# A change to a kernel

A Trainium2 kernel in raw Bass. Each change is traced through the code before it is run; then its result is given, and at the end why.

## The inputs

From the reference program:

~~~python
kernel_name = 'mk_adj_ffn_d1_adj_r2_1cf44f'
~~~

The reference program's inputs, by name, type and shape:

~~~text
x: float32 [32, 256, 128]
adj: float32 [256, 256]
L0_gnn_W_lin: float32 [128, 128]
L0_gnn_W_val: float32 [128, 128]
L0_gnn_a: float32 [4, 32]
L0_gnn_W_out: float32 [128, 128]
L0_gnn_src: int32 [256]
L0_gnn_dst: int32 [256]
L0_ffn_Wr: float32 [128, 8]
L0_ffn_br: float32 [8]
L0_ffn_W1: float32 [8, 128, 256]
L0_ffn_b1: float32 [8, 256]
L0_ffn_W2: float32 [8, 256, 128]
L0_ffn_b2: float32 [8, 128]
L0_ffn_gamma: float32 [128]
L0_ffn_beta: float32 [128]
~~~

## The kernel

This version passes the check below. Parts that the changes do not touch are left out, as marked.

~~~python
import concourse.bass as bass
from concourse import mybir
from contextlib import ExitStack
def gnn_moe_program(nc, x, adj, nets, a_row, router, w1, w2, edges_row, edges_col, br, biases, gamma, beta, out):
    f32 = mybir.dt.float32
    f32r = mybir.dt.float32r
    i32 = mybir.dt.int32
    u32 = mybir.dt.uint32
    ALU = mybir.AluOpType
    ACT = mybir.ActivationFunctionType
    AX = mybir.AxisListType
    ACTIVATION, VECTOR = mybir.EngineType.Activation, mybir.EngineType.DVE
    P = 128
    B, N, D = x.shape
    C = N // P
    E = edges_row.shape[1]
    K = E // P
    H = 4
    DH = D // H
    X = br.shape[0]
    F = w1.shape[1] // X
    FC = F // P
    EW = F
    assert EW == FC * D
    TOP = 2
    ROWS = B * H
    G = 2
    NP = B // G
    T = G * C
    CAPACITY = float(-(-B * N * 5 // 4 // X))
    SLOPE = 0.2
    LN_EPS = 1e-5
    LOG_EPS = 1e-8
    LOW = -1e30
    ctx = ExitStack()
    with ctx:
        def sb(name, shape, dt=f32):
            return ctx.enter_context(nc.sbuf_tensor(name, shape, dt))
        def sem(name):
            return ctx.enter_context(nc.semaphore(name))
# ... lines 41 to 52 left out
        a_sb = sb("a_sb", [P, D])
# ... lines 54 to 69 left out
        before = sb("before", [P, K * E])
# ... lines 71 to 93 left out
        z_lo = sb("z_lo", [P, 2 * T * D], f32r)
        gathered = sb("gathered", [P, 2 * G * 2 * E])
        q_low = sb("q_low", [P, 2 * G * E])
        act_q = sb("act_q", [P, 2 * G * E])
        av = sb("av", [P, 2 * G * K * D])
        target_hot, adj_pick = av[:, 0:K * N], av[:, K * N:2 * K * N]
        yT = sb("yT", [P, 2 * G * N])
        u = sb("u", [P, 2 * T * D])
        weighed = u
        logits_e = sb("logits_e", [P, K * ROWS])
        scan = sb("scan", [ROWS, E])
# ... lines 105 to 116 left out
        expertT = sb("expertT", [X, (TOP + 1) * B])
        weight_bc = sb("weight_bc", [P, B * 2 * TOP])
        offsets_i = sb("offsets_i", [P, B * TOP], i32)
        b1_sel = sb("b1_sel", [P, FC * TOP * B])
        b2_mix = sb("b2_mix", [P, B])
        w1_sel = sb("w1_sel", [P, 2 * G * TOP * 2 * EW], f32r)
        w2_sel = gathered
        hT = sb("hT", [P, 2 * G * TOP * FC * N])
        sT = yT
        w1_sb = hT
        uT_hi, uT_lo = z_hi, z_lo
        centred = q_low
        psum = ctx.enter_context(nc.psum_tensor("psum", [P, 8 * 512], f32))
        banks = [psum[:, n * 512:(n + 1) * 512] for n in range(8)]
        XCH = 8
        s_edges, s_nets, s_adj, s_route_in, s_w1_in, s_w2_in = (sem(n) for n in (
            "s_edges", "s_nets", "s_adj", "s_route_in", "s_w1_in", "s_w2_in"))
        s_x = [sem(f"s_x_in{n}") for n in range(XCH)]
        s_const, s_ident, s_prep, s_prep_pe, s_sorted, s_hots, s_adj_pe, s_adj_dve, s_log = (
            sem(n) for n in ("s_const", "s_ident", "s_prep", "s_prep_pe", "s_sorted", "s_hots",
                             "s_adj_pe", "s_adj_dve", "s_log"))
        s_same, s_mm, s_z_act, s_shift1, s_weighed, s_mult = (sem(n) for n in (
            "s_same", "s_mm", "s_z_act", "s_shift1", "s_weighed", "s_mult"))
        s_stats, s_mv, s_ve, s_rstd, s_z, s_zhi, s_zlo, s_G, s_gt, s_vp, s_vs, s_lr, s_e = (
            sem(n) for n in ("s_stats", "s_mv", "s_ve", "s_rstd", "s_z", "s_zhi", "s_zlo", "s_G", "s_gt",
                             "s_vp", "s_vs", "s_lr", "s_e"))
        s_sm, s_sm_pe, s_sm_act = sem("s_sm"), sem("s_sm_pe"), sem("s_sm_act")
        s_av, s_y, s_ys, s_o, s_x1, s_shift, s_u_dve, s_u_act, s_t, s_ut = (
            sem(n) for n in ("s_av", "s_y", "s_ys", "s_o", "s_x1", "s_shift", "s_u_dve", "s_u_act", "s_t", "s_ut"))
        s_rt, s_rt_pe, s_rt_act = sem("s_rt"), sem("s_rt_pe"), sem("s_rt_act")
        s_w1_hi, s_w1_lo, s_uhi, s_ulo, s_xb = (sem(n) for n in ("s_w1_hi", "s_w1_lo", "s_uhi", "s_ulo", "s_xb"))
        s_w1, s_w2, s_h, s_gelu, s_f, s_s, s_tr, s_c, s_res, s_out = (
            sem(n) for n in ("s_w1", "s_w2", "s_h", "s_gelu", "s_f", "s_s", "s_tr", "s_c", "s_res", "s_out"))
        block = ctx.enter_context(nc.Block())
        def live(n):
            return not isinstance(n, int) or 0 <= n < NP
        def turns(eng, lag, turn, first=0):
            head = max(lag + lag % 2, 2)
            for i in range(first, head):
                turn(i, i % 2)
            with eng.Fori(head // 2, NP // 2) as j:
                turn(2 * j, 0)
                turn(2 * j + 1, 1)
            for i in range(NP, NP + lag):
                turn(i, i % 2)
        def cut(t, b, width, at=0, n=None):
            return t[:, bass.ds(b * width + at, width if n is None else n)]
        def load_offsets(engine, first, graphs=G):
            _, values = nc.values_load_multi_w_load_instructions(
                offsets_i[0:1, bass.ds(first * TOP, graphs * TOP)], engines=[engine], min_val=0, max_val=(X - 1) * EW,
                skip_runtime_bounds_check_because="the offsets are clamped to the table where they are computed")
            return values
        W_LIN, W_VAL, W_OUT = (nets_sb[:, n * D:(n + 1) * D] for n in range(3))
        def layer_norm_scale(pool, n, s, done):
            var = cut(mean_var, s, 2 * T).rearrange("p (t k) -> p t k", k=2)[:, :, 1]
            nc.gpsimd.tensor_tensor(cut(var_eps, s, T), var, ln_eps[:, :], ALU.add).then_inc(s_ve, 1)
            pool.wait_ge(s_ve, done + n + 1)
            nc.gpsimd.tensor_tensor(cut(rstd, s, T), cut(var_eps, s, T), minus_half[:, :],
                                    ALU.pow).then_inc(s_rstd, 1)
        def layer_norm_shift(pool, n, s, done, shift_done):
            mean = cut(mean_var, s, 2 * T).rearrange("p (t k) -> p t k", k=2)[:, :, 0]
            nc.gpsimd.tensor_tensor(cut(minus_mean, s, T), mean, minus_one[:, :], ALU.mult).then_inc(s_mm, 1)
            layer_norm_scale(pool, n, s, done)
            pool.wait_ge(s_rstd, done + n + 1)
            nc.gpsimd.tensor_tensor(cut(shift, s, T), cut(minus_mean, s, T), cut(rstd, s, T),
                                    ALU.mult).then_inc(shift_done, 1)
        def statistics(src, s):
            for t in range(T):
                last = nc.vector.bn_stats(cut(stats, s, T * 6, t * 6, 6), src[:, t * D:(t + 1) * D])
            last.then_inc(s_stats, 1)
        def means(s):
            for t in range(T):
                last = nc.vector.bn_aggr(cut(mean_var, s, T * 2, t * 2, 2), cut(stats, s, T * 6, t * 6, 6))
            last.then_inc(s_mv, 1)
        def normed(dst, src, s, slots, done):
            for t in slots:
                last = nc.vector.tensor_scalar(dst[:, t * D:(t + 1) * D], src[:, t * D:(t + 1) * D],
                                               cut(mean_var, s, 2 * T, 2 * t, 1), cut(rstd, s, T, t, 1),
                                               ALU.subtract, ALU.mult)
            last.then_inc(done, 1)
        @block.sync
        def _(sp):
            step = B // XCH
            def load_x(n):
                sp.dma_start(x_sb[:, n * step * C * D:(n + 1) * step * C * D]
                             .rearrange("p (b k) -> p b k", b=step),
                             x[n * step:(n + 1) * step].rearrange("b (p c) d -> p b (c d)", p=P)
                             ).then_inc(s_x[n], 16)
# ... lines 205 to 207 left out
            sp.dma_start(nets_sb[:], nets).then_inc(s_nets, 16)
            sp.dma_start(a_sb[:], a_row.partition_broadcast(P)).then_inc(s_nets, 16)
            sp.dma_start(adj_sb[:].rearrange("p (c m) -> p c m", c=C),
                         adj.rearrange("(p c) m -> p c m", p=P)).then_inc(s_adj, 16)
# ... lines 212 to 219 left out
            sp.dma_start(w2_sb[:], w2).then_inc(s_w2_in, 16)
            with sp.Fori(0, NP) as n:
                sp.wait_ge(s_res, n + 1)
                sp.dma_start(out[bass.ds(n * G, G)].rearrange("b (p c) d -> p b (c d)", p=P),
                             cut(x_sb, n, T * D).rearrange("p (b k) -> p b k", b=G)).then_inc(s_out, 16)
            sp.wait_ge(s_out, 16 * NP)
        @block.gpsimd
        def _(pool):
            nc.gpsimd.iota(count_row[:], [[1, N]], base=0, channel_multiplier=0,
                           allow_small_or_imprecise_dtypes=True).then_inc(s_const, 1)
            nc.gpsimd.iota(edge_col[:], [[P, K]], base=0, channel_multiplier=1,
                           allow_small_or_imprecise_dtypes=True).then_inc(s_const, 1)
            nc.gpsimd.iota(node_col[:], [[1, C]], base=0, channel_multiplier=C,
                           allow_small_or_imprecise_dtypes=True).then_inc(s_const, 1)
            nc.gpsimd.iota(node_row[:].rearrange("p (c n) -> p c n", c=C), [[1, C], [C, P]], base=0,
                           channel_multiplier=0, allow_small_or_imprecise_dtypes=True).then_inc(s_const, 1)
            nc.gpsimd.memset(log_eps[:], LOG_EPS).then_inc(s_const, 1)
            nc.gpsimd.memset(same[:], 0.0).then_inc(s_const, 1)
            nc.gpsimd.memset(ones[:], 1.0).then_inc(s_const, 1)
            nc.gpsimd.memset(minus_half[:], -0.5).then_inc(s_const, 1)
            nc.gpsimd.memset(minus_one[:], -1.0).then_inc(s_const, 1)
            nc.gpsimd.memset(ln_eps[:], LN_EPS).then_inc(s_const, 1)
            nc.gpsimd.memset(ident[:], 0.0).then_inc(s_ident, 1)
            pool.wait_ge(s_ident, 1)
            nc.gpsimd.affine_select(out=ident[:], in_=ident[:], compare_op=ALU.not_equal, fill=1.0, base=0,
                                    pattern=[[-1, P]], channel_multiplier=1).then_inc(s_ident, 1)
            pool.wait_ge(s_const, 10)
            pool.wait_ge(s_nets, 32)
            def turn(i, r):
                if live(i - 1):
                    n, s = i - 1, (r + 1) % 2
                    pool.wait_ge(s_mv, n + 1)
                    layer_norm_shift(pool, n, s, 0, s_shift1)
                if live(i - 5):
                    n, s = i - 5, (r + 1) % 2
                    pool.wait_ge(s_lr, n + 1)
                    nc.gpsimd.tensor_tensor(
                        cut(weighed, s, G * K * D).rearrange("p (m d) -> p m d", d=D),
                        cut(act_q, s, G * K * D).rearrange("p (m d) -> p m d", d=D),
                        a_sb[:].unsqueeze(1).to_broadcast([P, G * K, D]), ALU.mult).then_inc(s_weighed, 1)
            turn(0, 0)
            turn(1, 1)
            pool.wait_ge(s_sorted, 2)
            turn(2, 0)
            for k in range(K):
                nc.gpsimd.tensor_scalar(cut(target_hot, k, N), count_row[:], sorted_col[:, 2 * k + 1:2 * k + 2],
                                        None, ALU.is_equal).then_inc(s_hots, 1)
            turn(3, 1)
            turns(pool, 5, turn, 4)
            pool.wait_ge(s_same, 1)
            nc.gpsimd.tensor_scalar(start_low[:], same[:, 0:E], -LOW, LOW, ALU.mult, ALU.add).then_inc(s_hots, 1)
            nc.gpsimd.tensor_scalar(is_last[:], same[:, 1:E + 1], -1.0, 1.0, ALU.mult,
                                    ALU.add).then_inc(s_hots, 1)
            for k in range(K):
                nc.gpsimd.tensor_scalar(cut(spread, k, N), node_row[:], sorted_col[:, 2 * k:2 * k + 1], None,
                                        ALU.is_equal).then_inc(s_hots, 1)
            pool.wait_ge(s_w1_hi, 1)
            nc.gpsimd.tensor_tensor(w1_parts[:, X * EW:2 * X * EW], w1_sb[:, 0:X * EW],
                                    w1_parts[:, 0:X * EW].bitcast(f32), ALU.subtract).then_inc(s_w1_lo, 1)
            def turn(n, s):
                pool.wait_ge(s_mv, NP + n + 1)
                if not isinstance(n, int) or n >= 2:
                    pool.wait_ge(s_u_act, n - 1)
                    pool.wait_ge(s_u_dve, n - 1)
                layer_norm_shift(pool, n, s, NP, s_shift)
            turns(pool, 0, turn)
            pool.wait_ge(s_route_in, 16 * 5)
            def turn(i, r):
                if live(i):
                    pool.wait_ge(s_uhi, i + 1)
                    nc.gpsimd.tensor_tensor(cut(uT_lo, r, G * N), cut(uT_sb, i, G * N),
                                            cut(uT_hi, r, G * N).bitcast(f32), ALU.subtract).then_inc(s_ulo, 1)
                if live(i - 4):
                    pool.wait_ge(s_mv, 2 * NP + i - 4 + 1)
                    layer_norm_scale(pool, i - 4, r, 2 * NP)
                if live(i):
                    pair = cut(x_sb, i, T * D).rearrange("p (t d) -> p t d", t=T)
                    nc.gpsimd.tensor_tensor(pair, pair, beta_sb[:].unsqueeze(1).to_broadcast([P, T, D]),
                                            ALU.add).then_inc(s_xb, 1)
            turns(pool, 4, turn)
        @block.scalar
        def _(act):
            nc.scalar.preload_act_table_set("natural_log_exp_and_others")
            act.wait_ge(s_prep_pe, 2)
            act.wait_ge(s_prep, PREP_GATHER)
            nc.scalar.copy(sorted_row[:], banks[6]).then_inc(s_sorted, 1)
            nc.scalar.copy(sorted_col[:], banks[7][:, 0:2 * K]).then_inc(s_sorted, 1)
            def turn(i, r):
                if live(i - 2):
                    n, s = i - 2, r
                    act.wait_ge(s_shift1, n + 1)
                    for t in range(C, T):
                        last = nc.scalar.activation(cut(z, s * T + t, D), cut(x_sb, n, T * D, t * D, D),
                                                    ACT.Identity, bias=cut(shift, s, T, t, 1),
                                                    scale=cut(rstd, s, T, t, 1))
                    last.then_inc(s_z_act, 1)
                    act.wait_ge(s_z_act, n + 1)
                    act.wait_ge(s_z, n + 1)
                    nc.scalar.copy(cut(z_hi, s, T * D), cut(z, s, T * D)).then_inc(s_zhi, 1)
                if live(i - 3):
                    n, s = i - 3, (r + 1) % 2
                    act.wait_ge(s_G, n + 1)
                    nc.scalar.copy(cut(gathered, s, G * 2 * E), psum[:, 2 * s * 512:(2 * s + G) * 512]
                                   ).then_inc(s_gt, 1)
                if live(i - 4):
                    n, s = i - 4, r
                    act.wait_ge(s_vp, n + 1)
                    nc.scalar.mul(cut(q_low, s, G * E), banks[4 + s], SLOPE)
                    nc.scalar.copy(cut(v_sb, n, G * K * D), banks[6 + s]).then_inc(s_vs, 1)
            turns(act, 4, turn)
            act.wait_ge(s_adj_dve, 2)
            nc.scalar.activation(log_adj[:], adj_edge[:], ACT.Ln, bias=log_eps[:]).then_inc(s_log, 1)
            act.wait_ge(s_sm, SM_SHIFTED)
            nc.scalar.activation(expo[:], shifted[:], ACT.Exp).then_inc(s_sm_act, 1)
            act.wait_ge(s_w1_in, 16)
            nc.scalar.copy(w1_parts[:, 0:X * EW], w1_sb[:, 0:X * EW]).then_inc(s_w1_hi, 1)
            def turn(i, r):
                if live(i - 2):
                    n, s = i - 2, r
                    act.wait_ge(s_y, n + 1)
                    nc.scalar.copy(cut(yT, s, G * N), banks[s]).then_inc(s_ys, 1)
                if live(i - 8):
                    n, s = i - 8, r
                    act.wait_ge(s_t, n + 1)
                    for g in range(G):
                        last = nc.scalar.activation(cut(uT_sb, n, G * N, g * N, N),
                                                    banks[4 + s][:, g * N:(g + 1) * N], ACT.Copy,
                                                    accum_out=cut(usum, n, G, g, 1))
                    last.then_inc(s_ut, 1)
                if live(i - 6):
                    n, s = i - 6, r
                    act.wait_ge(s_shift, n + 1)
                    if isinstance(i, int) and i >= NP:
                        act.wait_ge(s_t, n - 1)
                    for c in range(C):
                        t = C + c
                        last = nc.scalar.activation(cut(u, s * T + t, D), cut(x_sb, n, T * D, t * D, D),
                                                    ACT.Identity, bias=cut(shift, s, T, t, 1),
                                                    scale=cut(rstd, s, T, t, 1))
                    last.then_inc(s_u_act, 1)
            turns(act, 8, turn)
            for n, (at, src) in enumerate(((0, 1), (3, 7))):
                act.wait_ge(s_rt, (RT_MAX1, RT_MAX2)[n])
                nc.scalar.activation(route[:, (src + 2) * X:(src + 3) * X], route[:, src * X:(src + 1) * X],
                                     ACT.Exp, bias=small[:, at:at + 1],
                                     accum_out=small[:, at + 1:at + 2]).then_inc(s_rt_act, 1)
            act.wait_ge(s_rt, RT_DIFF)
            nc.scalar.activation(small[:, 8:9], small[:, 7:8], ACT.Exp).then_inc(s_rt_act, 1)
            nc.scalar.preload_act_table(ACT.Gelu)
            def split_u(n, s):
                nc.scalar.copy(cut(uT_hi, s, G * N), cut(uT_sb, n, G * N)).then_inc(s_uhi, 1)
            def choose_w1(s, g, offsets):
                for k in range(TOP):
                    chosen = w1_parts[:].rearrange("p (h e) -> p h e", h=2)[:, :, bass.ds(offsets[k], EW)]
                    last = nc.scalar.copy(cut(w1_sel, (s * G + g) * TOP + k, 2 * EW)
                                          .rearrange("p (h e) -> p h e", h=2), chosen)
                last.then_inc(s_w1, 1)
            for n in range(2):
                split_u(n, n)
            act.wait_ge(s_w1_lo, 1)
            act.wait_ge(s_rt, RT_OFFSETS)
            for m in range(G + 1):
                choose_w1(m // G, m % G, load_offsets(ACTIVATION, m, 1))
            act.wait_ge(s_rt, RT_B1)
            def turn(n, s):
                more = 2 if not isinstance(n, int) else min(NP - 1 - n, 2)
                if more:
                    offsets = load_offsets(ACTIVATION, n * G + G + 1, more)
                for g in range(G):
                    act.wait_ge(s_h, G * n + g + 1)
                    for k in range(TOP):
                        for c in range(FC):
                            last = nc.scalar.activation(
                                cut(hT, ((s * G + g) * TOP + k) * FC + c, N),
                                banks[2 * g + k][:, c * N:(c + 1) * N], ACT.Gelu,
                                bias=b1_sel[:, bass.ds(n * G + g + (c * TOP + k) * B, 1)])
                    last.then_inc(s_gelu, 1)
                    if g == 0 and more:
                        choose_w1((s + 1) % 2, 1, offsets[0:TOP])
                if more == 2:
                    choose_w1(s, 0, offsets[TOP:2 * TOP])
                    split_u(n + 2, s)
            for n in range(2):
                turn(n, n)
            with act.Fori(1, NP // 2 - 1) as j:
                turn(2 * j, 0)
                turn(2 * j + 1, 1)
            for n in range(NP - 2, NP):
                turn(n, n % 2)
        @block.vector
        def _(dve):
            prep = [0]
            def chain(ins, s, n, hold=True):
                n[0] += 1
                ins.then_inc(s, 1)
                if hold:
                    dve.wait_ge(s, n[0])
# ... lines 417 to 421 left out
            chain(nc.vector.scalar_tensor_tensor(out=key_row[:], in0=edges_row_i[:], scalar=float(E),
                                                 in1=count_row[:], op0=ALU.mult, op1=ALU.add),
                  s_prep, prep, False)
            chain(nc.vector.scalar_tensor_tensor(out=key_col[:], in0=edges_col_f[:, 0:K], scalar=float(E),
                                                 in1=edge_col[:], op0=ALU.mult, op1=ALU.add), s_prep, prep)
            for k in range(K):
                chain(nc.vector.tensor_scalar(cut(before, k, E), key_row[:], key_col[:, k:k + 1], None,
# ... lines 429 to 431 left out
            for k in range(K):
                for q in range(2):
                    chain(nc.vector.tensor_scalar(cut(placed, 2 * k + q, E), count_row[:], rank[:, k:k + 1],
                                                  edges_col_f[:, q * K + k:q * K + k + 1],
                                                  ALU.is_equal, ALU.mult), s_prep, prep, False)
            assert prep[0] == PREP_PLACED
            for k in range(K):
# ... lines 439 to 441 left out
            def turn(i, r):
                if isinstance(i, int) and i in (0, 2):
                    dve.wait_ge(s_x[i // 2], 16)
                if live(i - 1):
                    dve.wait_ge(s_stats, i)
                if live(i - 2):
                    n, s = i - 2, r
                    dve.wait_ge(s_rstd, n + 1)
                    normed(cut(z, s, T * D), cut(x_sb, n, T * D), s, range(C), s_z)
                if live(i - 1):
                    means((r + 1) % 2)
                if live(i):
                    statistics(cut(x_sb, i, T * D), r)
                if isinstance(i, int) and i == 2:
                    dve.wait_ge(s_sorted, 1)
                    for c in range(C):
                        chain(nc.vector.tensor_scalar(cut(source_of, c, E), cut(sorted_row, 0, E),
                                                      node_col[:, c:c + 1], None, ALU.is_equal),
                              s_prep, prep, False)
                    assert prep[0] == PREP_SOURCE
                if live(i - 2):
                    n, s = i - 2, r
                    dve.wait_ge(s_zhi, n + 1)
                    nc.vector.tensor_tensor(cut(z_lo, s, T * D), cut(z, s, T * D),
                                            cut(z_hi, s, T * D).bitcast(f32), ALU.subtract).then_inc(s_zlo, 1)
                if live(i - 5):
                    n, s = i - 5, (r + 1) % 2
                    dve.wait_ge(s_vs, n + 1)
                    nc.vector.tensor_tensor(cut(act_q, s, G * E), banks[4 + s], cut(q_low, s, G * E),
                                            ALU.max).then_inc(s_lr, 1)
                if live(i - 6):
                    n, s = i - 6, r
                    dve.wait_ge(s_weighed, n + 1)
                    nc.vector.tensor_reduce(cut(raw_logits, n, G * K * H),
                                            cut(weighed, s, G * K * D).rearrange("p (m d) -> p m d", d=DH),
                                            AX.X, ALU.add).then_inc(s_e, 1)
            for i in range(2):
                turn(i, i)
            dve.wait_ge(s_prep_pe, 1)
            for c in range(C):
                chain(nc.vector.tensor_scalar(cut(gather, 2 * c + 1, E), banks[6][:, E:2 * E],
                                              node_col[:, c:c + 1], None, ALU.is_equal),
                      s_prep, prep, c == C - 1)
            for c in range(C):
                chain(nc.vector.scalar_tensor_tensor(
                    out=cut(gather, 2 * c, E), in0=banks[6][:, 0:E], scalar=node_col[:, c:c + 1],
                    in1=cut(gather, 2 * c + 1, E).bitcast(f32), op0=ALU.is_equal, op1=ALU.add),
                    s_prep, prep, False)
            assert prep[0] == PREP_GATHER
            for i in range(2, 4):
                turn(i, i % 2)
            dve.wait_ge(s_hots, K)
            dve.wait_ge(s_adj_pe, 1)
            nc.vector.tensor_tensor(adj_pick, banks[5], target_hot, ALU.mult).then_inc(s_adj_dve, 1)
            dve.wait_ge(s_adj_dve, 1)
            nc.vector.tensor_reduce(adj_edge[:], adj_pick.rearrange("p (k m) -> p k m", k=K),
# ... lines 498 to 503 left out
            sm = [0]
            dve.wait_ge(s_e, NP)
            dve.wait_ge(s_log, 1)
            for k in range(K):
# ... lines 508 to 514 left out
            logits = banks[5][0:ROWS, 0:E]
            chain(nc.vector.tensor_tensor_scan(scan[:], start_low[0:ROWS], logits, LOW, ALU.add, ALU.max),
                  s_sm, sm)
            chain(nc.vector.tensor_tensor(at_last[:], scan[:], is_last[0:ROWS], ALU.mult), s_sm, sm)
            chain(nc.vector.tensor_tensor_scan(seg_max[:, ::-1], same[0:ROWS, E:0:-1], at_last[:, ::-1], 0.0,
                                               ALU.mult, ALU.add), s_sm, sm)
            chain(nc.vector.tensor_tensor(shifted[:], logits, seg_max[:], ALU.subtract), s_sm, sm, False)
            assert sm[0] == SM_SHIFTED
            dve.wait_ge(s_sm_act, 1)
            chain(nc.vector.tensor_tensor_scan(scan[:], same[0:ROWS, 0:E], expo[:], 0.0, ALU.mult, ALU.add),
                  s_sm, sm)
            chain(nc.vector.tensor_tensor(at_last[:], scan[:], is_last[0:ROWS], ALU.mult), s_sm, sm)
            chain(nc.vector.tensor_tensor_scan(seg_sum[:, ::-1], same[0:ROWS, E:0:-1], at_last[:, ::-1], 0.0,
                                               ALU.mult, ALU.add), s_sm, sm)
            chain(nc.vector.reciprocal(scan[:], seg_sum[:]), s_sm, sm)
            chain(nc.vector.tensor_tensor(attn[:], expo[:], scan[:], ALU.mult), s_sm, sm, False)
            assert sm[0] == SM_ATTN
            dve.wait_ge(s_sm_pe, 2)
            chain(nc.vector.tensor_copy(attn_e[:].rearrange("p (b k h) -> p b k h", b=B, k=K),
                                        banks[5][:, 0:K * ROWS].rearrange("p (k b h) -> p b k h", k=K, b=B)),
                  s_sm, sm)
            def scaled(n, s, i):
                dve.wait_ge(s_shift, n + 1)
                if isinstance(i, int) and i >= NP:
                    dve.wait_ge(s_t, n - 1)
                for t in range(C):
                    last = nc.vector.tensor_scalar(cut(u, s * T + t, D), cut(x_sb, n, T * D, t * D, D),
                                                   cut(rstd, s, T, t, 1), cut(shift, s, T, t, 1),
                                                   ALU.mult, ALU.add)
                last.then_inc(s_u_dve, 1)
            def turn(i, r):
                if live(i - 3):
                    n, s = i - 3, (r + 1) % 2
                    pair = cut(x_sb, n, T * D)
                    dve.wait_ge(s_o, n + 1)
                    nc.vector.tensor_tensor(pair, banks[2 + s], pair, ALU.add).then_inc(s_x1, 1)
                if live(i):
                    if isinstance(i, int) and i == 2:
                        dve.wait_ge(s_y, 1)
                    weights = attn_e[:].rearrange("p (b k h) -> p (b k) h", b=B, k=K)
                    weights = weights[:, bass.ds(i * G * K, G * K)].unsqueeze(3)
                    nc.vector.tensor_tensor(
                        cut(av, r, G * K * D).rearrange("p (k h d) -> p k h d", k=G * K, h=H),
                        cut(v_sb, i, G * K * D).rearrange("p (k h d) -> p k h d", k=G * K, h=H),
                        weights.to_broadcast([P, G * K, H, DH]), ALU.mult).then_inc(s_av, 1)
                if live(i - 3):
                    dve.wait_ge(s_x1, i - 3 + 1)
                if live(i - 4):
                    dve.wait_ge(s_stats, NP + i - 4 + 1)
                if live(i - 6):
                    scaled(i - 6, r, i)
                if live(i - 3):
                    statistics(cut(x_sb, i - 3, T * D), (r + 1) % 2)
                if live(i - 4):
                    means(r)
            turns(dve, 6, turn)
            rt = [0]
            def col(n):
                return route[:, n * X:(n + 1) * X]
            def softmax(at, out_at, src, n_act):
                chain(nc.vector.tensor_reduce(small[:, at:at + 1], src, AX.X, ALU.max, negate=True),
                      s_rt, rt, False)
                dve.wait_ge(s_rt_act, n_act)
                chain(nc.vector.reciprocal(small[:, at + 2:at + 3], small[:, at + 1:at + 2]), s_rt, rt)
                chain(nc.vector.tensor_scalar(col(out_at + 2), col(out_at + 1), small[:, at + 2:at + 3], None,
                                              ALU.mult), s_rt, rt)
            dve.wait_ge(s_route_in, 16 * 5)
            dve.wait_ge(s_rt_pe, 1)
            chain(nc.vector.scalar_tensor_tensor(out=col(1), in0=banks[6][0:B, 0:X], scalar=1.0 / N,
                                                 in1=br_sb[:], op0=ALU.mult, op1=ALU.add), s_rt, rt)
            softmax(0, 2, col(1), 1)
            assert rt[0] == RT_PROBS
            dve.wait_ge(s_rt_pe, 2)
            chain(nc.vector.reciprocal(col(6), banks[7][0:B, 0:X]), s_rt, rt)
            chain(nc.vector.tensor_scalar(col(6), col(6), CAPACITY / N, 1.0, ALU.mult, ALU.min), s_rt, rt)
            chain(nc.vector.tensor_tensor(col(7), col(4), col(6), ALU.mult), s_rt, rt)
            softmax(3, 8, col(7), 2)
            chain(nc.vector.max(col(11), col(10)), s_rt, rt)
# ... lines 593 to 597 left out
            chain(nc.vector.tensor_scalar(small[:, 12:12 + TOP], route[:, 12 * X:12 * X + TOP], float(EW),
                                          float((X - 1) * EW), ALU.mult, ALU.min), s_rt, rt, False)
            dve.wait_ge(s_rt_act, 3)
            chain(nc.vector.tensor_scalar(small[:, 9:10], small[:, 8:9], 1.0, None, ALU.add), s_rt, rt)
            chain(nc.vector.reciprocal(small[:, 10:11], small[:, 9:10]), s_rt, rt)
            chain(nc.vector.tensor_tensor(small[:, 11:12], small[:, 10:11], small[:, 8:9], ALU.mult), s_rt, rt)
            chain(nc.vector.tensor_tensor(
                spread_w[:].rearrange("p (b q) -> p b q", q=2 * TOP),
                ident[0:B, 0:B].unsqueeze(2).to_broadcast([B, B, 2 * TOP]),
                small[:, 10:10 + 2 * TOP].unsqueeze(1).to_broadcast([B, B, 2 * TOP]), ALU.mult),
                s_rt, rt, False)
            assert rt[0] == RT_SPREAD
# ... lines 610 to 632 left out
            def rows(i, r):
                if live(i - 3):
                    statistics(banks[6 + (r + 1) % 2], (r + 1) % 2)
                    dve.wait_ge(s_stats, 2 * NP + i - 3 + 1)
                if live(i - 4):
                    n, s = i - 4, r
                    dve.wait_ge(s_rstd, 2 * NP + n + 1)
                    dve.wait_ge(s_xb, n + 1)
                    if isinstance(n, int) and n == NP - 1:
                        dve.wait_ge(s_c, NP)
                    for t in range(T):
                        tile = cut(x_sb, n, T * D, t * D, D)
# ... lines 645 to 650 left out
                if live(i):
                    offsets = load_offsets(VECTOR, i * G)
                    for m in range(G * TOP):
                        g, k = m // TOP, m % TOP
                        last = nc.vector.tensor_scalar(
                            cut(w2_sel, r * G * TOP + m, FC * D), w2_sb[:, bass.ds(offsets[m], EW)],
                            cut(weight_bc, i, G * 2 * TOP, g * 2 * TOP + k, 1), None, ALU.mult)
                    last.then_inc(s_w2, 1)
                if live(i - 3):
                    n, s = i - 3, (r + 1) % 2
                    dve.wait_ge(s_mv, 2 * NP + n + 1)
                    for t in range(T):
                        last = nc.vector.scalar_tensor_tensor(
                            out=cut(centred, s * T + t, D), in0=banks[6 + s][:, t * D:(t + 1) * D],
                            scalar=cut(mean_var, s, 2 * T, 2 * t, 1), in1=gamma_sb[:],
                            op0=ALU.subtract, op1=ALU.mult)
                    last.then_inc(s_c, 1)
            def turn(i, r):
                after = isinstance(i, int) and i > NP
                if live(i - 3) and not after:
                    dve.wait_ge(s_tr, i - 3 + 1)
                drain = isinstance(i, int) and i == NP
                if drain:
                    rows(i, r)
                if live(i - 2):
                    n, s = i - 2, r
                    dve.wait_ge(s_f, n + 1)
                    for g in range(G):
                        last = nc.vector.scalar_tensor_tensor(
                            out=cut(sT, s * G + g, N), in0=banks[4 + s][:, g * N:(g + 1) * N],
                            scalar=cut(b2_mix, n, G, g, 1), in1=cut(uT_sb, n, G * N, g * N, N),
                            op0=ALU.add, op1=ALU.add)
                    last.then_inc(s_s, 1)
                if live(i - 3) and after:
                    dve.wait_ge(s_tr, i - 3 + 1)
                if not drain:
                    rows(i, r)
            turns(dve, 4, turn)
        @block.tensor
        def _(pe):
            def mm(out_, lhsT, rhs, start=True, stop=True):
                return nc.tensor.matmul(out_, lhsT, rhs, start=start, stop=stop)
            def stay_warm(n, spare):
                for _ in range(n):
                    mm(spare[:, 0:N], ones[:], count_row[:])
            pe.wait_ge(s_const, 10)
            stay_warm(4, banks[0])
            pe.wait_ge(s_prep, PREP_PLACED)
            for k in range(K):
                last = mm(banks[6], ones_r[:], cut(placed, k, 2 * E), k == 0, k == K - 1)
            last.then_inc(s_prep_pe, 1)
            pe.wait_ge(s_prep, PREP_PLACE)
            for j in range(K):
                for k in range(K):
                    last = mm(banks[7][:, 2 * j:2 * j + 2], cut(place, k, E, j * P, P),
                              edges_col_r[:].rearrange("p (q k) -> p k q", k=K)[:, k], k == 0, k == K - 1)
            last.then_inc(s_prep_pe, 1)
# ... lines 708 to 710 left out
            for k in range(K):
                for c in range(C):
                    last = mm(banks[5][:, k * N:(k + 1) * N], cut(source_of, c, E, k * P, P),
                              cut(adj_sb, c, N), c == 0, c == C - 1)
            last.then_inc(s_adj_pe, 1)
            pe.wait_ge(s_prep, PREP_GATHER)
            pe.wait_ge(s_nets, 32)
            def turn(i, r):
                if live(i - 2):
                    n, s = i - 2, r
                    pe.wait_ge(s_zlo, n + 1)
                    for g in range(G):
                        for c in range(C):
                            for part in (z_hi, z_lo):
                                last = mm(banks[2 * s + g], cut(part, s * T + g * C + c, D),
                                          cut(gather, c, 2 * E),
                                          c == 0 and part is z_hi, c == C - 1 and part is z_lo)
                    last.then_inc(s_G, 1)
                if live(i - 3):
                    n, s = i - 3, (r + 1) % 2
                    pe.wait_ge(s_gt, n + 1)
                    if not isinstance(n, int) or n >= 2:
                        pe.wait_ge(s_lr, n - 1)
                    for g in range(G):
                        for k in range(K):
                            mm(banks[4 + s][:, (g * K + k) * D:(g * K + k + 1) * D],
                               cut(gathered, s * G + g, 2 * E, k * P, P), W_LIN)
                    for g in range(G):
                        for k in range(K):
                            last = mm(banks[6 + s][:, (g * K + k) * D:(g * K + k + 1) * D],
                                      cut(gathered, s * G + g, 2 * E, E + k * P, P), W_VAL)
                    last.then_inc(s_vp, 1)
            for i in range(4):
                turn(i, i % 2)
            pe.wait_ge(s_adj_dve, 1)
            turns(pe, 3, turn, 4)
            pe.wait_ge(s_ident, 2)
            stay_warm(0, banks[3])
            pe.wait_ge(s_sm, SM_LOGITS)
            for k in range(K):
                last = nc.tensor.transpose(banks[5][0:ROWS, k * P:(k + 1) * P], cut(logits_e, k, ROWS), ident[:])
            last.then_inc(s_sm_pe, 1)
            stay_warm(11, banks[3])
            pe.wait_ge(s_sm, SM_ATTN)
            for k in range(K):
                last = nc.tensor.transpose(banks[5][:, k * ROWS:(k + 1) * ROWS], attn[:, k * P:(k + 1) * P],
                                           ident[0:ROWS, 0:ROWS])
            last.then_inc(s_sm_pe, 1)
            stay_warm(0, banks[3])
            pe.wait_ge(s_hots, 2 * K + 2)
            def turn(i, r):
                if isinstance(i, int) and i > NP + 1:
                    stay_warm(2, banks[0])
                if live(i - 7):
                    n, s = i - 7, (r + 1) % 2
                    pe.wait_ge(s_u_dve, n + 1)
                    pe.wait_ge(s_u_act, n + 1)
                    for t in range(T):
                        last = nc.tensor.transpose(banks[4 + s][:, t * P:(t + 1) * P],
                                                   cut(u, s * T + t, D), ident[:])
                    last.then_inc(s_t, 1)
                if live(i - 1):
                    n, s = i - 1, (r + 1) % 2
                    pe.wait_ge(s_av, n + 1)
                    for g in range(G):
                        for k in range(K):
                            last = mm(banks[s][:, g * N:(g + 1) * N], cut(av, (s * G + g) * K + k, D),
                                      cut(spread, k, N), k == 0, k == K - 1)
                    last.then_inc(s_y, 1)
                if live(i - 2):
                    n, s = i - 2, r
                    pe.wait_ge(s_ys, n + 1)
                    if isinstance(n, int) and n == NP - 1:
                        pe.wait_ge(s_x1, n - 1)
                    for t in range(T):
                        last = mm(banks[2 + s][:, t * D:(t + 1) * D], cut(yT, s * T + t, P), W_OUT)
                    last.then_inc(s_o, 1)
            turns(pe, 7, turn)
            pe.wait_ge(s_route_in, 16 * 5)
            pe.wait_ge(s_ut, NP)
            mm(banks[6][0:B, 0:X], usum[:], router_sb[:]).then_inc(s_rt_pe, 1)
            stay_warm(3, banks[0])
            pe.wait_ge(s_rt, RT_PROBS)
            mm(banks[7][0:B, 0:X], ones[0:B, 0:B], route[:, 4 * X:5 * X]).then_inc(s_rt_pe, 1)
            stay_warm(8, banks[0])
            pe.wait_ge(s_rt, RT_SPREAD)
            mm(banks[7][:, 0:B * 2 * TOP], ones[0:B, :], spread_w[:]).then_inc(s_rt_pe, 1)
            stay_warm(1, banks[0])
            pe.wait_ge(s_rt, RT_DENSE)
# ... lines 800 to 805 left out
            for c in range(FC):
                mm(banks[7][:, c * TOP * B:(c + 1) * TOP * B], biases_sb[:, c * P:(c + 1) * P], expertT[:, 0:TOP * B])
            mm(banks[7][:, FC * TOP * B:(FC * TOP + 1) * B], biases_sb[:, F:F + D],
               expertT[:, TOP * B:(TOP + 1) * B]).then_inc(s_rt_pe, 1)
            def turned_back(n, s):
                pe.wait_ge(s_s, n + 1)
                for t in range(T):
                    last = nc.tensor.transpose(banks[6 + s][:, t * P:(t + 1) * P], cut(sT, s * T + t, P), ident[:])
                last.then_inc(s_tr, 1)
            def turn(i, r):
                drain = isinstance(i, int) and i == NP
                for g in range(G):
                    if live(i):
                        n, s = i, r
                        pe.wait_ge(s_w1, G * n + g + 1)
                        if g == 0:
                            pe.wait_ge(s_ulo, n + 1)
                        if not isinstance(n, int) or n >= 1:
                            pe.wait_ge(s_gelu, G * (n - 1) + g + 1)
                        for k in range(TOP):
                            for c in range(FC):
                                m = (s * G + g) * TOP + k
                                for half, part in ((0, uT_hi), (0, uT_lo), (1, uT_hi)):
                                    last = mm(banks[2 * g + k][:, c * N:(c + 1) * N],
                                              cut(w1_sel, 2 * m + half, EW, c * P, P),
                                              cut(part, s * G + g, N),
                                              (half, part) == (0, uT_hi), half == 1)
                        last.then_inc(s_h, 1)
                    if live(i - 2) and g == 0 and not drain:
                        turned_back(i - 2, r)
                    if live(i - 1):
                        n, s = i - 1, (r + 1) % 2
                        if g == 0:
                            pe.wait_ge(s_w2, n + 1)
                        pe.wait_ge(s_gelu, G * n + g + 1)
                        for k in range(TOP):
                            for c in range(FC):
                                m = (s * G + g) * TOP + k
                                last = mm(banks[4 + s][:, g * N:(g + 1) * N], cut(w2_sel, m * FC + c, D),
                                          cut(hT, m * FC + c, N), k == 0 and c == 0,
                                          k == TOP - 1 and c == FC - 1)
                        if g == G - 1:
                            last.then_inc(s_f, 1)
                if drain:
                    turned_back(i - 2, r)
            turns(pe, 2, turn)
PREP_PLACED = 12
PREP_PLACE = 14
PREP_GATHER = 18
PREP_SOURCE = 20
SM_LOGITS = 2
SM_SHIFTED = 6
SM_ATTN = 11
RT_MAX1 = 2
RT_PROBS = 4
RT_MAX2 = 8
RT_DIFF = 12
RT_SPREAD = 19
RT_OFFSETS = 22
RT_DENSE = 25
RT_TURNED = 26
RT_B1 = 27
def kernel(**inputs):
# ... lines 869 to 873 left out
    P = 128
    W1, b1, W2 = get["L0_ffn_W1"], get["L0_ffn_b1"], get["L0_ffn_W2"]
    X, D, F = W1.shape
    src, dst = get["L0_gnn_src"], get["L0_gnn_dst"]
    K = src.shape[0] // P
# ... lines 879 to 895 left out
    for name, a in arrays.items():
        a = np.ascontiguousarray(a)
        given[f"in_{name}"] = a
        args.append(nc.dram_tensor(f"in_{name}", a.shape, mybir.dt.from_np(a.dtype), kind="ExternalInput").ap())
    args.append(nc.dram_tensor("out_y", get["x"].shape, mybir.dt.float32, kind="ExternalOutput").ap())
# ... lines 901 to 904 left out
~~~

## The check

Each version is built for the chip and then run in the instruction-level simulator with its race detector on. The run must end, and the outputs must be finite and agree with the reference within bounds. A version can fail by a data race, a semaphore race, a deadlock, NaN or inf, wrong values, a read of memory that it has not written, or a refusal by the build. The simulator fills memory that was never written with NaN and refuses most reads of bytes that still belong to an earlier tile. The race detector takes semaphore waits and drains, with what follows from them, as order. Queue order serves between TensorE's matmuls and transposes, except in the row-tile case below; on another engine it does not order a compute instruction's write after an earlier compute instruction's read, whatever the distance. It also counts as data races, when nothing orders them, two engines on one PSUM bank and 32-partition quadrant, reads included; two matmuls from different row tiles of one tiling mode into one bank and quadrant; and two Pool instructions in which different Q7 cores both read or both write the same 16 partitions, the cores being counted from each operand's start partition. A wait on an engine's compute instruction covers its earlier compute instructions. Most reads of SBUF or PSUM bytes last written under another tensor's name are refused, padding included.

## Change 1, to the kernel above

~~~diff
--- before.py
+++ after.py
@@ -135,6 +135,7 @@
         s_const, s_ident, s_prep, s_prep_pe, s_sorted, s_hots, s_adj_pe, s_adj_dve, s_log = (
             sem(n) for n in ("s_const", "s_ident", "s_prep", "s_prep_pe", "s_sorted", "s_hots",
                              "s_adj_pe", "s_adj_dve", "s_log"))
+        s_qp, s_ql, s_weighed_last = sem("s_qp"), sem("s_ql"), sem("s_weighed_last")
         s_same, s_mm, s_z_act, s_shift1, s_weighed, s_mult = (sem(n) for n in (
             "s_same", "s_mm", "s_z_act", "s_shift1", "s_weighed", "s_mult"))
         s_stats, s_mv, s_ve, s_rstd, s_z, s_zhi, s_zlo, s_G, s_gt, s_vp, s_vs, s_lr, s_e = (
@@ -180,6 +181,11 @@
             pool.wait_ge(s_rstd, done + n + 1)
             nc.gpsimd.tensor_tensor(cut(shift, s, T), cut(minus_mean, s, T), cut(rstd, s, T),
                                     ALU.mult).then_inc(shift_done, 1)
+        def times_a(engine, n, s, done):
+            engine.tensor_tensor(
+                cut(weighed, s, G * K * D).rearrange("p (m d) -> p m d", d=D),
+                cut(act_q, s, G * K * D).rearrange("p (m d) -> p m d", d=D),
+                a_sb[:].unsqueeze(1).to_broadcast([P, G * K, D]), ALU.mult).then_inc(done, 1)
         def statistics(src, s):
             for t in range(T):
                 last = nc.vector.bn_stats(cut(stats, s, T * 6, t * 6, 6), src[:, t * D:(t + 1) * D])
@@ -250,13 +256,10 @@
                     n, s = i - 1, (r + 1) % 2
                     pool.wait_ge(s_mv, n + 1)
                     layer_norm_shift(pool, n, s, 0, s_shift1)
-                if live(i - 5):
+                if live(i - 5) and not (isinstance(i, int) and i - 5 == NP - 1):
                     n, s = i - 5, (r + 1) % 2
                     pool.wait_ge(s_lr, n + 1)
-                    nc.gpsimd.tensor_tensor(
-                        cut(weighed, s, G * K * D).rearrange("p (m d) -> p m d", d=D),
-                        cut(act_q, s, G * K * D).rearrange("p (m d) -> p m d", d=D),
-                        a_sb[:].unsqueeze(1).to_broadcast([P, G * K, D]), ALU.mult).then_inc(s_weighed, 1)
+                    times_a(nc.gpsimd, n, s, s_weighed)
             turn(0, 0)
             turn(1, 1)
             pool.wait_ge(s_sorted, 2)
@@ -323,8 +326,9 @@
                                    ).then_inc(s_gt, 1)
                 if live(i - 4):
                     n, s = i - 4, r
+                    act.wait_ge(s_qp, n + 1)
+                    nc.scalar.mul(cut(q_low, s, G * E), banks[4 + s], SLOPE).then_inc(s_ql, 1)
                     act.wait_ge(s_vp, n + 1)
-                    nc.scalar.mul(cut(q_low, s, G * E), banks[4 + s], SLOPE)
                     nc.scalar.copy(cut(v_sb, n, G * K * D), banks[6 + s]).then_inc(s_vs, 1)
             turns(act, 4, turn)
             act.wait_ge(s_adj_dve, 2)
@@ -466,12 +470,18 @@
                                             cut(z_hi, s, T * D).bitcast(f32), ALU.subtract).then_inc(s_zlo, 1)
                 if live(i - 5):
                     n, s = i - 5, (r + 1) % 2
-                    dve.wait_ge(s_vs, n + 1)
+                    dve.wait_ge(s_ql, n + 1)
                     nc.vector.tensor_tensor(cut(act_q, s, G * E), banks[4 + s], cut(q_low, s, G * E),
                                             ALU.max).then_inc(s_lr, 1)
+                if isinstance(i, int) and i == NP + 4:
+                    dve.wait_ge(s_lr, NP)
+                    times_a(nc.vector, NP - 1, (NP - 1) % 2, s_weighed_last)
                 if live(i - 6):
                     n, s = i - 6, r
-                    dve.wait_ge(s_weighed, n + 1)
+                    if isinstance(n, int) and n == NP - 1:
+                        dve.wait_ge(s_weighed_last, 1)
+                    else:
+                        dve.wait_ge(s_weighed, n + 1)
                     nc.vector.tensor_reduce(cut(raw_logits, n, G * K * H),
                                             cut(weighed, s, G * K * D).rearrange("p (m d) -> p m d", d=DH),
                                             AX.X, ALU.add).then_inc(s_e, 1)
@@ -533,6 +543,7 @@
             chain(nc.vector.tensor_copy(attn_e[:].rearrange("p (b k h) -> p b k h", b=B, k=K),
                                         banks[5][:, 0:K * ROWS].rearrange("p (k b h) -> p b k h", k=K, b=B)),
                   s_sm, sm)
+            dve.wait_ge(s_vs, NP)
             def scaled(n, s, i):
                 dve.wait_ge(s_shift, n + 1)
                 if isinstance(i, int) and i >= NP:
@@ -731,10 +742,12 @@
                     pe.wait_ge(s_gt, n + 1)
                     if not isinstance(n, int) or n >= 2:
                         pe.wait_ge(s_lr, n - 1)
+                        pe.wait_ge(s_vs, n - 1)
                     for g in range(G):
                         for k in range(K):
-                            mm(banks[4 + s][:, (g * K + k) * D:(g * K + k + 1) * D],
-                               cut(gathered, s * G + g, 2 * E, k * P, P), W_LIN)
+                            last = mm(banks[4 + s][:, (g * K + k) * D:(g * K + k + 1) * D],
+                                      cut(gathered, s * G + g, 2 * E, k * P, P), W_LIN)
+                    last.then_inc(s_qp, 1)
                     for g in range(G):
                         for k in range(K):
                             last = mm(banks[6 + s][:, (g * K + k) * D:(g * K + k + 1) * D],
~~~

### Trace

1. The hunks in order.
 - Three new semaphores: s_qp, s_ql, s_weighed_last.
 - New helper `times_a(engine, n, s, done)`: reads act_q and a_sb, writes weighed (u).
 - Pool turn: the multiply is skipped when `i - 5 == NP - 1`; otherwise it is the same instruction.
 - ACT turn: waits s_qp, then the mul from bank 4+s to q_low increments s_ql; then waits s_vp and copies bank 6+s to v_sb with s_vs.
 - DVE turn: max waits s_ql instead of s_vs. At `i == NP + 4` it waits s_lr and runs the multiply on DVE. The last reduce waits s_weighed_last.
 - DVE, before phase two: `dve.wait_ge(s_vs, NP)`.
 - PE turn: extra wait `s_vs >= n - 1`; the last q matmul increments s_qp.

2. Counts of the new semaphores. PE raises s_qp once per n, so NP in all, and ACT waits n+1. ACT raises s_ql once per n and DVE waits n+1. Each has one incrementing engine working in order, so a value names one set of instructions. s_weighed_last gets one increment from DVE and one wait for 1. Pool now raises s_weighed NP-1 times, for n = 0..NP-2. The largest remaining wait is reduce n = NP-2, which needs NP-1. The counts meet.

3. Do the special cases land on real integers? `turns(pool, 5, turn, 4)` has head 6 and a drain over NP..NP+4. At i = NP+4, n = NP-1 and i is an integer, so the skip acts exactly there. On DVE the call for the first phase is in left-out lines (498 to 503). Its reduce has to reach i = NP+5 for `dve.wait_ge(s_e, NP)` to be met, so i = NP+4 occurs; max at i-5 = NP-1 occurs there too. The Fori steps over pairs up to NP//2, and NP//2 pairs cover the phase only with NP even. Then r = 0 at NP+4, so the max uses s = 1, and `(NP - 1) % 2` is 1. The slots agree.

4. Can PE overwrite bank 4+s while it is still read? For n, PE waits `s_lr >= n - 1`, so max n-2 is complete. That max waited `s_ql >= n - 1`, so mul n-2 is complete as well. At n = 2 both waits want 1; at n = 9 they want 8, covering item 7 in the same parity. Banks 4 and 5 are clear. For bank 5's earlier use, `pe.wait_ge(s_adj_dve, 1)` stands before n = 1, as printed.

5. Can PE overwrite bank 6+s under the v copy? The old route was s_lr after s_vs. That route has gone, because max no longer waits for the copy. The new `pe.wait_ge(s_vs, n - 1)` says copy n-2 is complete. For n = 0 and 1, bank 6 and 7 had prep readers: DVE's gather reads of bank 6 are closed by PREP_GATHER. ACT's sorted copies come ahead of its s_gt increment, which PE waits for. Closed by the added wait.

6. Do two engines meet in a bank now that ACT starts sooner? ACT's mul of n reads bank 4+s while PE writes bank 6+s: different banks. DVE's max reads bank 4+s only after s_ql of the same n, so the two reads of one bank do not overlap. ACT then copies bank 6+s while DVE reads 4+s. PE may meanwhile write the n+1 banks, 5-s and 7-s, guarded as in steps 4 and 5. The Trainium skill's PSUM page makes even read against read on one bank and quadrant a collision; here s_ql separates that pair. Is s_qp a sound signal? It sits on the last q matmul, and the TensorE page says matmuls complete in program order, so all four are in.

7. q_low and gathered. Mul n overwrites q_low[s], last read by max n-2. ACT waits s_qp n+1, raised by a matmul issued after PE saw s_lr n-1. Ordered. The gathered copy of n overwrites what PE's v matmuls of n-2 read: those are in PE turn n+1, while G of n is in turn n+2, and ACT waits s_G n+1. Ordered without s_vs.

8. act_q and weighed in the steady state. Max n overwrites act_q[s], read by Pool's multiply n-2. The preceding DVE turn waited s_weighed n-1 for reduce n-2. Pool's multiply n overwrites weighed[s], read by reduce n-2; that reduce is in DVE turn n+4, before max n in turn n+5, so s_lr n+1 covers it. For the last max (n = NP-1), turn NP+3 waited s_weighed NP-2. That is still satisfied and still covers Pool's item NP-3.

9. The new DVE multiply. It reads act_q slot 1 written by max NP-1: `dve.wait_ge(s_lr, NP)` is a completion wait on that very instruction. It writes weighed slot 1, last read by reduce NP-3 in turn NP+3. Queue order would not serve for this write after read, but the s_lr NP wait covers DVE's earlier instructions, that reduce included. Pool's multiply of NP-2 may run at the same time, on slot 0 of both buffers; disjoint. The last reduce waits s_weighed_last 1 before reading. Both inputs are full 128-partition SBUF operands starting in one quadrant, so the VectorE hang clause does not apply, and the broadcast reads a_sb by a zero step, as on Pool.

10. Who orders a_sb for DVE? DVE has no printed wait on s_nets. PE waits s_nets 32 before its turns, and s_qp, s_ql and DVE's wait follow from it. Both DMAs on s_nets sum to exactly 32, so the full value means both landed. The read is ordered transitively.

11. v_sb in phase two. av reads v_sb written by ACT. Formerly DVE had it through s_vs; now s_ql NP would leave copy NP-1 uncovered. `dve.wait_ge(s_vs, NP)` is placed before the first av turn and covers all copies. ACT does its last copy before its Ln, so the wait is met.

12. What did Pool's dropped `s_lr >= NP` protect? After its turns Pool writes start_low, is_last and spread, whose declarations are left out. The remaining s_lr NP-1 implies s_qp NP-1, raised in PE turn NP+1 after that turn's G matmuls of n = NP-1. So every gather read is still covered. s_same's increment is in left-out lines. Phase two on Pool begins with `s_mv >= NP + 1`, raised by DVE long after reduce NP-1, and ACT's and DVE's writes into u follow s_shift. The alias `weighed = u` is therefore safe.

13. Cycles? PE turn n+3 waits s_vs n-1, from ACT turn n+2. That turn needs s_G n (PE turn n+1), s_z n+1 (DVE turn n+2) and s_vp n-1 (PE turn n+1). DVE turn n+2 needs s_ql n-2 and s_weighed n-3, which are earlier. In the drain, DVE turn NP+4 needs s_ql NP, from ACT turn NP+3, which needs s_qp NP from PE turn NP+2. Nothing points forward. The left-out sync lines 212 to 219 could hold a wait, but none is printed on s_weighed apart from the ones in the DVE turn.

14. Weighing. No fault survives. The riskiest new accesses are the PE write of bank 6+s, closed by `pe.wait_ge(s_vs, n - 1)`, and the DVE write of weighed slot 1, closed by `dve.wait_ge(s_lr, NP)`. The arithmetic is unchanged. The forecast is a pass, the remaining doubt lying in left-out aliases and waits.

Verdict before the run: it passes the check (chance of passing: 92 in 100).

### Result

The version passed the check.

## Why change 1 passed

A near version failed with a semaphore race:

~~~text
SemaphoreRace: DVE (I-1348) waits for semaphore $129 s_weighed >= 15, which can be met by Pool (I-202) (incremented it to 15) and also by DVE (I-1346) (incremented it to 16): on hardware the wait may pass after either.
~~~

From that version to this one:

~~~diff
--- before.py
+++ after.py
@@ -136,5 +136,5 @@
             sem(n) for n in ("s_const", "s_ident", "s_prep", "s_prep_pe", "s_sorted", "s_hots",
                              "s_adj_pe", "s_adj_dve", "s_log"))
-        s_qp, s_ql = sem("s_qp"), sem("s_ql")
+        s_qp, s_ql, s_weighed_last = sem("s_qp"), sem("s_ql"), sem("s_weighed_last")
         s_same, s_mm, s_z_act, s_shift1, s_weighed, s_mult = (sem(n) for n in (
             "s_same", "s_mm", "s_z_act", "s_shift1", "s_weighed", "s_mult"))
@@ -182,9 +182,9 @@
             nc.gpsimd.tensor_tensor(cut(shift, s, T), cut(minus_mean, s, T), cut(rstd, s, T),
                                     ALU.mult).then_inc(shift_done, 1)
-        def times_a(engine, n, s):
+        def times_a(engine, n, s, done):
             engine.tensor_tensor(
                 cut(weighed, s, G * K * D).rearrange("p (m d) -> p m d", d=D),
                 cut(act_q, s, G * K * D).rearrange("p (m d) -> p m d", d=D),
-                a_sb[:].unsqueeze(1).to_broadcast([P, G * K, D]), ALU.mult).then_inc(s_weighed, 1)
+                a_sb[:].unsqueeze(1).to_broadcast([P, G * K, D]), ALU.mult).then_inc(done, 1)
         def statistics(src, s):
             for t in range(T):
@@ -260,5 +260,5 @@
                     n, s = i - 5, (r + 1) % 2
                     pool.wait_ge(s_lr, n + 1)
-                    times_a(nc.gpsimd, n, s)
+                    times_a(nc.gpsimd, n, s, s_weighed)
             turn(0, 0)
             turn(1, 1)
@@ -476,8 +476,11 @@
                 if isinstance(i, int) and i == NP + 4:
                     dve.wait_ge(s_lr, NP)
-                    times_a(nc.vector, NP - 1, (NP - 1) % 2)
+                    times_a(nc.vector, NP - 1, (NP - 1) % 2, s_weighed_last)
                 if live(i - 6):
                     n, s = i - 6, r
-                    dve.wait_ge(s_weighed, n + 1)
+                    if isinstance(n, int) and n == NP - 1:
+                        dve.wait_ge(s_weighed_last, 1)
+                    else:
+                        dve.wait_ge(s_weighed, n + 1)
                     nc.vector.tensor_reduce(cut(raw_logits, n, G * K * H),
                                             cut(weighed, s, G * K * D).rearrange("p (m d) -> p m d", d=DH),
~~~

The easiest place to break was DVE turn NP + 4, where the new DVE multiply stands directly before the reduce of n = NP-2. That reduce reads weighed slot 0, which Pool writes, and the drain puts nothing else between them. In the near version `times_a(nc.vector, NP - 1, (NP - 1) % 2)` also ended in `.then_inc(s_weighed, 1)`. The message gives the wait as >= 15, met by Pool I-202 (to 15) and by DVE I-1346 (to 16), so NP is 16 and the wait is `dve.wait_ge(s_weighed, n + 1)` for n = 14. DVE's multiply waits only `s_lr` NP, not Pool's item 14. With the count at 14, DVE's increment could make 15 and release the reduce while Pool was still writing slot 0. That stale read follows from the code; no run shows it.

Here DVE's multiply raises `s_weighed_last`, Pool alone raises `s_weighed`, to 15, and the reduce of n = 15 takes `dve.wait_ge(s_weighed_last, 1)`. Each value then names one instruction. The rule comes from the check and the message: no wait may be met by an increment that it did not count, unless that increment is ordered after the wait or after the increments that the wait counted. The buffers stay ordered: `dve.wait_ge(s_lr, NP)` covers act_q slot 1 and the reduce of n = 13. `pe.wait_ge(s_vs, n - 1)` keeps PE off bank 6+s while ACT copies it.

On a chip. No chip run of this version is shown, and a pass in the simulator leaves that open.

The trace in hindsight. The forecast was right. Step 2 decided it: one incrementing engine per new semaphore, NP-1 increments left on `s_weighed`, and a largest remaining wait of NP-1, that is 15 of 15. Step 9 supplied the rest, noting that Pool's item NP-2 may still be running beside DVE's multiply. Step 11 was incomplete: `dve.wait_ge(s_log, 1)` also covers the last v_sb copy, since ACT's Ln follows it. Step 3 rested on left-out lines for DVE's call of the turns, and step 12 on left-out ones for `s_same` and aliases; the pass settles these for the simulator only. Step 14 ranked other accesses as riskiest and passed over the semaphore that the near version broke.

To carry over. When one item of a pipelined stage moves to another engine, check every wait on the stage's semaphore, those for earlier items included: if the new engine's increment can stand in for the old engine's outstanding one, give the moved item its own semaphore, order its increment after that outstanding one or after the wait, or have the wait count both.
